# A change to a kernel

A Trainium2 kernel in raw Bass. Each change is traced through the code before it is run; then its result is given, and at the end why.

## The inputs

From the reference program:

~~~python
kernel_name = 'mk_perceiver_d1_seqx_r2_88ca54'
~~~

The reference program's inputs, by name, type and shape:

~~~text
x: float32 [8, 64, 512]
ctx_1024: float32 [8, 512, 512]
L0_xattn_w_cq: float32 [512]
L0_xattn_b_cq: float32 []
L0_xattn_w_c: float32 [512]
L0_xattn_b_c: float32 []
L0_xattn_w_q: float32 [512]
L0_xattn_b_q: float32 []
L0_xattn_W_l: float32 [512, 2048]
L0_xattn_b_l: float32 [512]
L0_attn_Wqkv_w: float32 [1536, 512]
L0_attn_Wqkv_b: float32 [1536]
L0_attn_conv_w: float32 [512, 512, 3]
L0_attn_conv_b: float32 [512]
L0_attn_out_w: float32 [512, 512]
L0_attn_out_b: float32 [512]
L0_ffn_gate_w: float32 [14, 512]
L0_ffn_w1: float32 [14, 512, 1024]
L0_ffn_b1: float32 [14, 1024]
L0_ffn_w2: float32 [14, 1024, 512]
L0_ffn_b2: float32 [14, 512]
~~~

## The kernel

This version passes the check below. Parts that the changes do not touch are left out, as marked.

~~~python
from contextlib import ExitStack
import concourse.bass as bass
from concourse import mybir
F32 = mybir.dt.float32
F32R = mybir.dt.float32r
I32 = mybir.dt.int32
U32 = mybir.dt.uint32
BF16 = mybir.dt.bfloat16
ALU = mybir.AluOpType
ACT = mybir.ActivationFunctionType
AX = mybir.AxisListType
P = 128
B, S = 8, 64
D = 512
Q = 512
KT = D // P
N = B * S
NT = N // P
H, DH = 16, 32
HR = P // DH
E, F = 14, 1024
FT = F // P
MAX_BLOCKS = E + (2 * N - 1) // P + 1
OVER = MAX_BLOCKS - E
MORE = N // P - 1
ROW_BLOCKS = E + E * MORE + 1
EPS = 1e-5
# ... lines 28 to 35 stand in the diff
    ctx = ExitStack()
    with ctx:
        def sb(name, shape, dt=F32):
            return ctx.enter_context(nc.sbuf_tensor(name, shape, dt))
        def overlaid(name, rounded_name, shape):
            with nc.sbuf_tensor(name, shape, F32) as plain:
                pass
            return plain, sb(rounded_name, shape, F32R)
        def sem(name):
            return ctx.enter_context(nc.semaphore(name))
        rows_dram = nc.dram_tensor("rows_dram", [ROW_BLOCKS * P, D], F32).ap()
        ident = sb("ident", [P, P])
        ones = sb("ones", [P, E * MORE])
        ones_bf = sb("ones_bf", [P, P], BF16); before_bf = sb("before_bf", [P, P], BF16)
        before = sb("before", [P, P])
        expert_row_i = sb("expert_row_i", [P, E], I32); over_row_i = sb("over_row_i", [P, OVER], I32)
        causal = sb("causal", [P, S])
        eps = sb("eps", [P, 1])
        ident_bf = sb("ident_bf", [P, P], BF16); zero_bf = sb("zero_bf", [P, P], BF16)
        causal_bf = sb("causal_bf", [P, 8, S], BF16)
        expert_row = sb("expert_row", [P, E])
        over_row = sb("over_row", [P, OVER])
        slot_row = before
        wcq = sb("wcq", [P, KT]); wq = sb("wq", [P, KT]); wc = sb("wc", [P, KT])
        scal = sb("scal", [P, 3]); bsum = sb("bsum", [P, 1])
# ... lines 61 to 67 stand in the diff
        xr = cT_r[:, :, :].rearrange("p a (u n) -> p (a u) n", n=KT * P).rearrange(
            "p (a u) (k n) -> p a u k n", a=2, n=P)
        w1, w1_lo = overlaid("w1", "w1_lo", [P, 2, KT * F])
        w2, w2_lo = overlaid("w2", "w2_lo", [P, 2, FT * D])
        wl = w2[:, :, :].rearrange("p a (k n) -> p (a k) n", n=D)
        w1_tiles = w1[:, :, :].rearrange("p a (k n) -> p (a k) n", n=D)
        conv = w1_tiles[:, KT:4 * KT, :]
        wo = wl[:, 2 * KT:3 * KT, :]
        wqkv, wqkv_lo = overlaid("wqkv", "wqkv_lo", [P, KT, 3 * D])
        q_hi = w1_lo[:, :, :].rearrange("p a (k n) -> p (a k) n", n=D)[:, 0:KT, :]
        k_hi, v_hi = (w2_lo[:, :, :].rearrange("p a (k n) -> p (a k) n", n=D)[:, KT * i:KT * (i + 1), :]
                      for i in range(2))
        qkv_hi = (q_hi, k_hi, v_hi)
        c_raw, c_hi = overlaid("c_raw", "c_hi", [P, KT, N])
        A1, w1_hi = overlaid("A1", "w1_hi", [P, 2 * 2 * KT * Q])
# ... lines 83 to 93 left out
        last_w, last_wT = (c_flat[:, at:at + 1024].rearrange("p (i t s) -> p i t s", i=2, t=NT) for at in (0, 1024))
        A2, A2r = overlaid("A2", "A2r", [P, 3 * KT * N + KT * B * (S + 2)])
        zero_rows = A2[:, 7680:8192]
        cwT = A2[:, 0:2048].rearrange("p (k n) -> p k n", k=KT)
        c2qT, ccT, cqT = (A2[:, at:at + D].rearrange("p (k n) -> p k n", k=KT) for at in (2048, 2560, 3072))
# ... lines 99 to 119 left out
        att_f, att_r = overlaid("att_f", "att_r", [P, 2 * Q])
        att = att_f[:, 0:Q]
        attT = att_f[:, Q:2 * Q].rearrange("p (k n) -> p k n", k=KT); c2q = sb("c2q", [P, D])
        slot_row_i = c2q[:, 0:P].bitcast(I32); last_w2 = c2q[:, P:2 * P]
        over_e, over_r = (c2q[:, at:at + E * MORE] for at in (2 * P, 2 * P + P // 2))
        over_e_i, over_r_i = over_e.bitcast(I32), over_r.bitcast(I32)
        st = sb("st", [P, NT, 6]); mv = sb("mv", [P, NT, 2])
        sd = sb("sd", [P, NT]); rstd = sb("rstd", [P, NT])
        nmax = sb("nmax", [P, NT]); asum = sb("asum", [P, NT]); arec = sb("arec", [P, NT])
        msum = sb("msum", [P, NT])
        mT = sb("mT", [1, 2, S]); mmax = sb("mmax", [1, 2]); msb = sb("msb", [1, 2])
        batt = sb("batt", [P, NT, 2]); q2cT = sb("q2cT", [P, KT, B])
        hmax = sb("hmax", [P, H]); hsum = sb("hsum", [P, 2, H]); hrec = sb("hrec", [P, 2, H])
        lg = sb("lg", [P, NT, E]); lgc = sb("lgc", [P, NT, E]); lneg = sb("lneg", [P, NT]); top2 = sb("top2", [P, NT, 2])
        lsum = sb("lsum", [P, NT])
# ... lines 135 to 141 stand in the diff
        slot = sb("slot", [P, E])
        slot_c = sb("slot_c", [P, 2, E]); key = sb("key", [P, E, MORE]); base_slot = sb("base_slot", [P, 2])
        slot_k = sb("slot_k", [P, 2, NT]); slot_i = sb("slot_i", [P, 2, NT], I32)
        rank = sb("rank", [P, 2]); rel = sb("rel", [P, 2, 2, NT]); early = sb("early", [P, 2, NT]); wgot = sb("wgot", [P, 2, NT]); late = sb("late", [P, 2, NT])
        G = 3 * FT // 4
        CH = G // 2
        c_hi_all = c_hi[:, :, :].rearrange("p k n -> p (k n)")
        w2_hi = [[A2r[:, 6144:7168], A2r[:, 7168:8192], wqkv_lo_flat[:, 4096:5120]],
                 [c_hi_all[:, 0:1024], c_hi_all[:, 1024:2048], wqkv_lo_flat[:, 5120:6144]]]
        h_hi = [v[:, 0:G * P].rearrange("p (f n) -> p f n", f=G) for v in (A2r[:, 1024:2048], att_r[:, :])]
        h_lo = A2r[:, 3072:5120].rearrange("p (u f n) -> p u f n", u=2, f=FT)[:, :, 0:G, :]
        c_hi_flat = c_hi[:, :, :].rearrange("p k n -> p (k n)")
        c_raw_flat = c_raw[:, :, :].rearrange("p k n -> p (k n)")
        ahead = [[wqkv_lo_flat[:, 0:F], wqkv_lo_flat[:, F:2 * F], A2r[:, 0:F], A2r[:, F:2 * F]],
                 [c_hi_flat[:, 0:F], c_hi_flat[:, F:2 * F],
                  w1_lo[:, 1, 2 * F:3 * F], w1_lo[:, 1, 3 * F:4 * F]]]
        ahead_raw = [[wqkv_flat[:, 0:F], wqkv_flat[:, F:2 * F], A2[:, 0:F], A2[:, F:2 * F]],
                     [c_raw_flat[:, 0:F], c_raw_flat[:, F:2 * F],
# ... lines 160 to 165 stand in the diff
        cnt = c2q[:, 3 * P:3 * P + NT * 2 * E].rearrange("p (t e) -> p t e", t=NT)
        blk_f = sb("blk_f", [P, 2, MAX_BLOCKS]); blk_i = sb("blk_i", [P, 2, MAX_BLOCKS], I32)
        steps = sb("steps", [P, 4])
        np_f = sb("np_f", [P, 4]); np_s = sb("np_s", [P, 2]); pairs_i = sb("pairs_i", [P, 2], I32)
        b1_sb = sb("b1_sb", [P, 2, FT])
        banks = ctx.enter_context(nc.psum_tensor("banks", [P, 8, 512], F32))
        pb = [banks[:, i, :] for i in range(8)]
        Z = pb[0:4]
        SC, TR, CQ, MI = pb[4:8]
        FB, PT, TB, PS, PO = pb[0:2], pb[2:4], pb[4], banks[:, 5:7, :], pb[7]
        LG = pb[6][:, 0:E]
        CNT = pb[5]
        HALF = (pb[4][:, 0:D // 2], pb[5][:, 0:D // 2])
        HP, HT, XT, YP = (pb[0:2], pb[2:4]), pb[4:6], pb[6], pb[7]
        XF = pb[2:4]
# ... lines 181 to 188 left out
        wqkv_in, conv_in, wo_in, params_in = map(sem, ("wqkv_in", "conv_in", "wo_in", "params_in"))
# ... lines 190 to 214 left out
        sel_ready, count_psum, wsel_ready, wselT_psum = map(sem, ("sel_ready", "count_psum", "wsel_ready", "wselT_psum"))
        slots_ready, blocks_ready, scattered = map(sem, ("slots_ready", "blocks_ready", "scattered"))
        zero_made, rows_zeroed = sem("zero_made"), sem("rows_zeroed")
# ... lines 218 to 224 left out
        y_taken = sem("y_taken")
# ... lines 226 to 233 left out
        def tile(n):
            return slice(n * P, (n + 1) * P)
# ... lines 236 to 256 left out
        def wl_half(i):
            at = KT * WL_ORDER[i // 2] + KT * (i % 2) // 2
            return slice(at, at + KT // 2)
        WL_ORDER = (0, 3, 1, 2)
# ... lines 261 to 268 left out
        def _(sp):
# ... lines 270 to 320 left out
            def load_half(b, half, arrived):
                u, at = b % 2, slice(2 * half * F, 2 * (half + 1) * F)
                sp.dma_start(w1[:, u, at].rearrange("p (k f) -> p k f", k=2),
# ... lines 324 to 367 left out
        def _(act):
# ... lines 369 to 376 left out
            def copy_cT(l, n):
                act.wait_ge(cT_psum, NT * l + n + 1)
                nc.scalar.activation((c_hi if l == 1 else cT)[:, :, tile(n)], turn_bank(l, n)[:, :].rearrange(
# ... lines 380 to 448 left out
            for n in range(1, NT):
                turn_weights(n)
                high_part(2, n - 1)
                exp_maxima(n)
                if n == 2:
                    for i in range(4):
                        high_qkv(i)
                copy_c2qT(n)
                high_part(1, n)
                high_part(3, n)
                if n >= 2:
                    copy_cT(1, n - 2)
# ... lines 461 to 467 stand in the diff
            def take(g):
                act.wait_ge(filled, g + 1)
                what, n = FILLS[g][0:2]
                bank = FB[g % 2]
                if what == "v":
                    nc.scalar.activation(vN[:, n, :], bank[:, :], ACT.Copy).then_inc(fill_taken, 1)
                    act.wait_ge(fill_taken, g + 1)
                    act.sem_inc(v_ready, 1)
                    return
                if what == "conv":
                    f = FILLS[g][2]
                    nc.scalar.activation(qT[:, f, 2 * P * n:2 * P * (n + 1)],
# ... lines 480 to 597 left out
            def high_w2(b, u, loaded):
                act.wait_ge(w2_in[u], loaded)
                for i in range(CH):
                    at = slice(2 * i * D, 2 * (i + 1) * D)
                    nc.scalar.activation(w2_hi[u][i], w2[:, u, at], ACT.Copy).then_inc(w2_high, 1)
            def store_first(b, u):
                act.wait_ge(y_taken, b + 2)
                act.dma_start(rows_dram[b * P:(b + 1) * P, :], ysb[:, u, :]).then_inc(y_free[u], 16)
            def store_y(b, u, turn=None):
                row = rows_of(act, b)
                if turn is not None:
                    act.wait_ge(y_psum, b + 3)
                    act.wait_ge(y_free[u], 16 * turn)
                    nc.scalar.activation(ysb[:, u, :], YP[:, :], ACT.Copy).then_inc(y_taken, 1)
                act.wait_ge(y_taken, b + 2)
# ... lines 613 to 647 left out
        def _(pool):
            nc.gpsimd.memset(ident[:, :], 0.0).then_inc(pool_step, 1)
# ... lines 650 to 652 left out
            nc.gpsimd.affine_select(out=ident[:, :], in_=ident[:, :], pattern=[[-1, P]], compare_op=ALU.not_equal,
                                    fill=1.0, base=0, channel_multiplier=1).then_inc(consts, 1)
            pool.wait_ge(consts, 1)
            nc.gpsimd.affine_select(out=before[:, :], in_=before[:, :], pattern=[[1, P]], compare_op=ALU.is_gt,
                                    fill=0.0, base=0, channel_multiplier=-1).then_inc(consts, 1)
            for j in range(2):
                pool.wait_ge(consts, 2 + j)
                v = causal[S * j:S * (j + 1), :]
                nc.gpsimd.affine_select(out=v, in_=v, pattern=[[-1, S]], compare_op=ALU.is_ge, fill=MASKED,
                                        base=0, channel_multiplier=1).then_inc(consts, 1)
            pool.wait_ge(consts, 4)
            nc.gpsimd.memset(ones[:, :], 1.0).then_inc(consts, 1)
            nc.gpsimd.memset(ones_bf[:, :], 1.0).then_inc(consts, 1)
            nc.gpsimd.memset(batt[:, :, :], 0.0).then_inc(consts, 1)
            nc.gpsimd.iota(expert_row_i[:, :], pattern=[[1, E]], base=0, channel_multiplier=0).then_inc(consts, 1)
# ... lines 668 to 680 stand in the diff
                pool.wait_ge(hrec_ready, m + 1)
                nc.gpsimd.tensor_tensor(prb[:, m % 2], prb[:, m % 2],
                                        hrec[:, m % 2, :].unsqueeze(2).to_broadcast([P, H, S]),
                                        ALU.mult).then_inc(pr_ready, 1)
            for i in range(4, 6):
                pool.wait_ge(qkv_high, i + 1)
                nc.gpsimd.tensor_tensor(wqkv_lo[:, :, sixth(i)], wqkv[:, :, sixth(i)],
                                        sixth_hi(i).bitcast(F32), ALU.subtract).then_inc(pool_low, 1)
            pool.wait_ge(z_psum, NT)
            pool.wait_ge(rows_zeroed, 16)
            for side in (0, S + 1):
                nc.gpsimd.memset(o_hi[:, :, :, side:side + 1].bitcast(F32), 0.0).then_inc(pads_ready, 1)
# ... lines 693 to 697 left out
            for m in range(2 * NT):
                if m == 2:
                    for i in range(4, 6):
                        pool.wait_ge(conv_high, i + 1)
                        tap, ks, tiles = conv_half(i)
                        nc.gpsimd.tensor_tensor(conv_lo[:, tiles, :], conv[:, tiles, :],
                                                conv_hi[tap][:, ks, :].bitcast(F32), ALU.subtract) \
# ... lines 705 to 738 left out
        def _(dve):
            step = [0]
            def link(ins):
                step[0] += 1
                ins.then_inc(dve_step, 1)
                dve.wait_ge(dve_step, step[0])
            def norm(n, by_scalar=False):
                link(nc.vector.bn_stats(st[:, n, :], x_res[:, n, :]))
                var, r, h = mv[:, n, 1:2], rstd[:, n:n + 1], sd[:, n:n + 1]
                if by_scalar:
# ... lines 749 to 751 left out
                    nc.vector.tensor_scalar(cn[:, n, :], x_res[:, n, :], mv[:, n, 0:1], r,
                                            ALU.subtract, ALU.mult).then_inc(normed, 1)
# ... lines 754 to 758 left out
                for _ in range(3):
                    link(nc.vector.tensor_scalar(h, r, r, var, ALU.mult, ALU.mult))
                    link(nc.vector.scalar_tensor_tensor(r, h, 3.0 * scale * scale, r, ALU.subtract, ALU.mult))
                    scale = -2.0 * scale ** 3
                link(nc.vector.tensor_scalar(r, r, 1.0 / scale, None, ALU.mult))
                nc.vector.tensor_scalar(cn[:, n, :], x_res[:, n, :], mv[:, n, 0:1], r,
                                        ALU.subtract, ALU.mult).then_inc(normed, 1)
            def norm_others():
# ... lines 767 to 775 left out
                for _ in range(3):
                    link(nc.vector.tensor_tensor(h, r, r, ALU.mult))
                    link(nc.vector.tensor_tensor(h, h, var, ALU.mult))
                    link(nc.vector.scalar_tensor_tensor(r, h, 3.0 * scale * scale, r, ALU.subtract, ALU.mult))
                    scale = -2.0 * scale ** 3
                link(nc.vector.tensor_scalar(r, r, 1.0 / scale, None, ALU.mult))
            def normalise(n):
                nc.vector.tensor_scalar(cn[:, n, :], x_res[:, n, :], mv[:, n, 0:1], rstd[:, n:n + 1],
                                        ALU.subtract, ALU.mult).then_inc(normed, 1)
# ... lines 785 to 802 left out
            def token_maxima(n):
# ... lines 804 to 806 left out
                nc.vector.tensor_tensor(mT[:, :, :], mT[:, :, :], mmax[:, :].unsqueeze(2).to_broadcast([1, 2, S]),
                                        ALU.subtract).then_inc(msub_ready, 1)
# ... lines 809 to 827 left out
            def low_part(part, n):
                dve.wait_ge(part_high[part], n + 1)
                nc.vector.tensor_tensor(pieces(part, n)[:, 1], source(part, n), pieces(part, n)[:, 0].bitcast(F32),
                                        ALU.subtract).then_inc(part_low[part], 1)
            def low_wl(i):
                dve.wait_ge(wl_high, i + 1)
                nc.vector.tensor_tensor(wl_lo[:, wl_half(i), :], wl[:, wl_half(i), :],
                                        wl_hi[:, wl_half(i), :].bitcast(F32), ALU.subtract).then_inc(wl_low, 1)
            def low_qkv(i):
                dve.wait_ge(qkv_high, i + 1)
                nc.vector.tensor_tensor(wqkv_lo[:, :, sixth(i)], wqkv[:, :, sixth(i)],
                                        sixth_hi(i).bitcast(F32), ALU.subtract).then_inc(qk_low, 1)
# ... lines 840 to 847 left out
                                        q2cT[:, :, 2 * n:2 * n + 2].unsqueeze(3).to_broadcast([P, KT, 2, S]),
                                        ALU.mult).then_inc(cqT_ready, 1)
            def times_c2q(n):
                dve.wait_ge(c2qT_ready, n + 1)
                nc.vector.tensor_tensor(ccT, c2qT, cT[:, :, tile(n)], ALU.mult).then_inc(cc_ready, 1)
            def add_z(n):
                dve.wait_ge(z_psum, n + 1)
                link(nc.vector.tensor_tensor(x_res[:, n, :], Z[n][:, :], x_res[:, n, :], ALU.add))
                norm(n)
            def low_c(n):
                dve.wait_ge(cT_ready, NT + n + 1)
                nc.vector.tensor_tensor(c_lo[:, :, tile(n)], turn_bank(1, n)[:, :].rearrange("p (k n) -> p k n", k=KT),
                                        c_hi[:, :, tile(n)].bitcast(F32), ALU.subtract).then_inc(c_low, 1)
# ... lines 861 to 866 stand in the diff
            norm_others()
            for n in range(1, NT):
                normalise(n)
            score_maxima(0)
            low_part(0, 1)
            dve.wait_ge(score_params_in, 16 * SCORE_PARAMS)
            link(nc.vector.tensor_reduce(bsum[:, :], scal[:, :], AX.X, ALU.add))
            token_sums(0)
            low_part(0, 2)
            widen(1)
            token_maxima(0)
            low_part(0, 3)
# ... lines 879 to 893 left out
            for n in range(1, NT):
# ... lines 895 to 903 left out
                    widen(3)
                if n == 2:
                    low_qkv(0)
                    low_qkv(1)
                times_batch_sum(n)
                low_part(1, n)
                times_c2q(n)
                low_part(3, n)
                if n + 1 < NT:
                    score_maxima(n + 1)
                    token_sums(n + 1)
                if n == 1:
# ... lines 916 to 921 stand in the diff
                if n >= 2:
                    low_c(n - 2)
            low_part(2, NT - 1)
            add_z(NT - 2)
            dve.wait_ge(consts, CONSTS)
            link(nc.vector.tensor_copy(ident_bf[:, :], ident[:, :]))
            link(nc.vector.tensor_copy(before_bf[:, :], before[:, :]))
            link(nc.vector.tensor_copy(causal_bf[:, :, :], causal[:, :].unsqueeze(1).to_broadcast([P, 8, S])))
            link(nc.vector.tensor_copy(expert_row[:, :], expert_row_i[:, :]))
            link(nc.vector.tensor_copy(over_row[:, :], over_row_i[:, :]))
            link(nc.vector.tensor_scalar(offset[:, :], expert_row[:, :], float(P), None, ALU.mult))
            link(nc.vector.tensor_scalar(beyond[:, :], expert_row[:, :], float(P * (MORE - 1)), float(P * (E - 1)),
                                         ALU.mult, ALU.add))
            link(nc.vector.tensor_scalar(level[:, :], over_row[:, 0:MORE], float(P), None, ALU.mult))
# ... lines 936 to 940 left out
            def softmax(m):
# ... lines 942 to 947 left out
                nc.vector.tensor_tensor(sco[:, u], scores, hmax[:, :].unsqueeze(2).to_broadcast([P, H, S]),
                                        ALU.subtract).then_inc(sub_ready, 1)
# ... lines 950 to 955 left out
            def take_out(m):
# ... lines 957 to 968 left out
                for w in range(2):
                    dve.wait_ge(o_ready, 2 * m + w + 1)
                    for hp in range(2):
                        k, b = w + 2 * hp, 2 * (n % 2)
                        at = 2 * P * w + P * hp
                        nc.vector.scalar_tensor_tensor(
                            o_lo[n // 2][:, k, b:b + 2, 1:S + 1],
                            out_bank(w)[:, at:at + P].rearrange("p (b s) -> p b s", b=2),
                            qkv_b[:, 2 * KT + k:2 * KT + k + 1],
                            o_hi[:, k, 2 * n:2 * n + 2, 1:S + 1].bitcast(F32), ALU.add, ALU.subtract).then_inc(o_low, 1)
            def low_conv(i):
                dve.wait_ge(conv_high, i + 1)
                tap, ks, tiles = conv_half(i)
                nc.vector.tensor_tensor(conv_lo[:, tiles, :], conv[:, tiles, :], conv_hi[tap][:, ks, :].bitcast(F32),
                                        ALU.subtract).then_inc(conv_low, 1)
# ... lines 984 to 986 left out
            def finish(n):
                dve.wait_ge(out_psum, n + 1)
                nc.vector.tensor_tensor(x_res[:, n, :], pb[(len(FILLS) + n) % 2][:, :], x_res[:, n, :], ALU.add) \
# ... lines 990 to 1027 left out
            def place(n):
                pos = cnt[:, n, 0:E]
                link(nc.vector.scalar_tensor_tensor(far[:, :], pos, float(P), beyond[:, :], ALU.is_ge, ALU.mult))
# ... lines 1031 to 1036 left out
            def place_rest():
# ... lines 1038 to 1042 left out
                link(nc.vector.scalar_tensor_tensor(a, pos, float(P), beyond[:, :].unsqueeze(1).to_broadcast(per),
# ... lines 1044 to 1050 left out
            def list_blocks():
                upto = cnt[:, NT - 1, E:2 * E]
                link(nc.vector.tensor_tensor(more[:, :, :], upto.unsqueeze(2).to_broadcast([P, E, MORE]),
                                             level[:, :].unsqueeze(1).to_broadcast([P, E, MORE]), ALU.is_gt))
                flat = [v[:, :, :].rearrange("p e q -> p (e q)") for v in (made, more, key)] + [over_e, over_r]
                link(nc.vector.tensor_tensor_scan(flat[0], ones[:, :], flat[1], 0.0, ALU.mult, ALU.add))
                for c in range(4):
                    link(nc.vector.tensor_scalar(np_f[:, c:c + 1], made[:, E - 1, MORE - 1:MORE], 2.0 * c, None,
                                                 ALU.is_gt))
                link(nc.vector.tensor_reduce(np_s[:, 0:1], np_f[:, :], AX.X, ALU.add))
                link(nc.vector.tensor_scalar(np_s[:, 1:2], np_s[:, 0:1], float(E // 2 - 1), None, ALU.add))
                link(nc.vector.tensor_scalar(np_s[:, 0:1], np_s[:, 0:1], float(E // 2), None, ALU.add))
# ... lines 1063 to 1070 left out
                link(nc.vector.tensor_scalar(blk_f[:, 1, E:MAX_BLOCKS], blk_f[:, 1, E:MAX_BLOCKS], -1.0,
                                             float(ROW_BLOCKS - 1), ALU.mult, ALU.add))
# ... lines 1073 to 1075 left out
            def find_last():
                dve.wait_ge(blocks_ready, 1)
                for c in range(2):
                    first = E - 2 + c
                    at = [blk_f[:, 1, first + i:first + i + 7:2] for i in (0, 2)]
                    base = base_slot[:, c:c + 1]
                    link(nc.vector.tensor_tensor(steps[:, :], at[1], at[0], ALU.subtract))
                    link(nc.vector.tensor_tensor(steps[:, :], steps[:, :], np_f[:, :], ALU.mult))
                    link(nc.vector.tensor_reduce(base, steps[:, :], AX.X, ALU.add))
                    link(nc.vector.tensor_scalar(base, base, float(P), float(P * first - 1), ALU.mult, ALU.add))
            def split_lo(b, u, parts, done=0):
                for i, k in enumerate(parts):
                    dve.wait_ge(hi_ready, KT * b + done + i + 1)
                    part = slice(k * F, (k + 1) * F)
                    nc.vector.tensor_tensor(w1_lo[:, u, part], w1[:, u, part], w1_hi[:, u, part].bitcast(F32),
                                            ALU.subtract).then_inc(lo_ready, 1)
            def split_lo_ahead(b, parts):
                for k in parts:
                    dve.wait_ge(hi_ready, KT * b + k + 1)
                    nc.vector.tensor_tensor(ahead[b][k], ahead_raw[b][k], ahead_hi[b][k].bitcast(F32),
                                            ALU.subtract).then_inc(lo_ready, 1)
            def take_xT(b, u):
# ... lines 1098 to 1100 left out
                turned = (XF[b] if isinstance(b, int) and b < 2 else XT)[:, :].rearrange("p (k n) -> p k n", k=KT)
                nc.vector.tensor_copy(xr[:, 0, u], turned).then_inc(xT_hi, 1)
                dve.wait_ge(xT_hi, b + 1)
                nc.vector.tensor_tensor(xr[:, 1, u], turned, xr[:, 0, u].bitcast(F32), ALU.subtract) \
# ... lines 1105 to 1169 left out
                if not isinstance(b, int) or b:
                    dve.wait_ge(hT_psum, b)
                for c in range(2):
                    nc.vector.tensor_copy(hpre[:, c * 512:(c + 1) * 512], HP[u][c][:, :]).then_inc(hpre_ready, 1)
            dve.wait_ge(lexp_done, 2 * NT)
            link(nc.vector.reciprocal(lsum[:, :], lsum[:, :]))
            link(nc.vector.tensor_tensor(top2[:, :, :], top2[:, :, :], lsum[:, :].unsqueeze(2)
                                         .to_broadcast([P, NT, 2]), ALU.mult))
            link(nc.vector.tensor_reduce(wsum[:, :], top2[:, :, :], AX.X, ALU.add))
            link(nc.vector.tensor_scalar(wsum[:, :], wsum[:, :], 1e-10, None, ALU.max))
            link(nc.vector.reciprocal(wsum[:, :], wsum[:, :]))
            link(nc.vector.tensor_tensor(wk[:, :, :], top2[:, :, :], wsum[:, :].unsqueeze(2)
# ... lines 1182 to 1188 stand in the diff
                    at = slice(2 * i * D, 2 * (i + 1) * D)
                    nc.vector.tensor_tensor(w2_lo[:, u, at], w2[:, u, at], w2_hi[u][i].bitcast(F32), ALU.subtract) \
                        .then_inc(w2_low, 1)
            def low_h(b, u):
                dve.wait_ge(h_high, b + 1)
                nc.vector.tensor_tensor(h_lo[:, u], hT[:, u, 0:G, :], h_hi[u].bitcast(F32), ALU.subtract) \
                    .then_inc(h_low, 1)
            def take_y(b, u, turn):
                dve.wait_ge(y_psum, b + 3)
                dve.wait_ge(y_free[u], 16 * turn)
                nc.vector.tensor_copy(ysb[:, u, :], YP[:, :]).then_inc(y_taken, 1)
            take_h(0, 0)
# ... lines 1201 to 1208 stand in the diff
            take_y(0, 0, 1)
            find_last()
            take_h(2, 0)
            split_lo(3, 1, range(KT))
            take_xT(3, 1)
            take_y(1, 1, 1)
            for count, n in ((h_low, 2), (w2_low, 2 * CH)):
                dve.sem_inc(count, n)
            low_w2(2, 0)
            low_h(2, 0)
            take_h(3, 1)
            pairs = pair_count(dve)
            with dve.Fori(2, pairs) as i:
                for u in range(2):
                    take_xT(2 * i + u, u)
                    split_lo(2 * i + u, u, range(KT))
                    low_w2(2 * i + u - 1, 1 - u)
                    low_h(2 * i + u - 1, 1 - u)
                    take_h(2 * i + u, u)
# ... lines 1228 to 1239 stand in the diff
                    link(nc.vector.tensor_scalar(last_w[:, i, n, :], slot_row[:, :], rel[:, i, 0, n:n + 1],
                                                 wk[:, n, 0:1], ALU.is_equal, ALU.mult))
                    link(nc.vector.tensor_scalar(last_w2[:, :], slot_row[:, :], rel[:, i, 1, n:n + 1], wk[:, n, 1:2],
                                                 ALU.is_equal, ALU.mult))
                    ins = nc.vector.tensor_tensor(last_w[:, i, n, :], last_w[:, i, n, :], last_w2[:, :], ALU.add)
                    if n < NT - 1:
                        link(ins)
                ins.then_inc(last_ready, 1)
                dve.wait_ge(last_ready, i + 1)
            take_y(2 * last, 0, last + 1)
            for i in range(2):
# ... lines 1251 to 1256 stand in the diff
                                                    cn[:, n, :], ALU.mult, ALU.add))
            def close(n):
                y = got[:, n, 0, :]
                dve.wait_ge(last_psum, n + 1)
                link(nc.vector.tensor_tensor(y, pb[n][:, :], cn[:, n, :], ALU.add))
                nc.vector.tensor_scalar(y, y, CLIP, -CLIP, ALU.min, ALU.max).then_inc(clipped, 1)
            for n in range(NT):
                add_gathered(n, 0)
                add_gathered(n, 1)
            for n in range(NT - 1):
                close(n)
            close(NT - 1)
# ... lines 1269 to 1272 left out
        def _(pe):
            mm = nc.tensor.matmul
            def transposes(bank, src):
                for k in range(KT):
                    ins = nc.tensor.transpose(bank[:, tile(k)], src[:, tile(k)], ident[:, :])
# ... lines 1278 to 1282 left out
            def scores(n):
# ... lines 1284 to 1287 left out
                for k in range(KT):
                    for j in range(2):
                        ins = mm(SC[S * j:S * (j + 1), :], cwT[:, k, n * P + S * j:n * P + S * (j + 1)],
                                 ctxT[:, j, k, :], start=(k == 0), stop=(k == KT - 1))
                ins.then_inc(s_psum, 1)
            def project(n, part, ks=range(KT)):
                pe.wait_ge(part_low[part], n + 1)
                high, low = pieces(part, n)[:, 0], pieces(part, n)[:, 1]
                for k in ks:
                    if n == 0 and k % 2 == 0:
                        pe.wait_ge(wl_low, 2 * WL_ORDER.index(part) + k // 2 + 1)
                    at = KT * part + k
                    mm(Z[n][:, :], high[:, k, :], wl_hi[:, at, :], start=(part == 0 and k == 0), stop=False)
                    mm(Z[n][:, :], high[:, k, :], wl_lo[:, at, :], start=False, stop=False)
                    ins = mm(Z[n][:, :], low[:, k, :], wl_hi[:, at, :], start=False,
# ... lines 1303 to 1306 left out
            def row_terms(n):
# ... lines 1308 to 1311 left out
                for k in range(KT):
                    ins = mm(MI[:, 0:1], cT[:, k, tile(n)], wc[:, k:k + 1], start=(k == 0), stop=(k == KT - 1))
                ins.then_inc(r_psum, 1)
            def turn_weights(n):
# ... lines 1316 to 1320 left out
                nc.tensor.transpose(MI[0:1, P:2 * P], msum[:, n:n + 1], ident[:, :]).then_inc(mT_psum, 1)
            def attend(n):
# ... lines 1323 to 1328 left out
                for k in range(KT):
                    for j in range(2):
                        ins = mm(CQ[S * j:S * (j + 1), :], attT[:, k, S * j:S * (j + 1)], ctxN[:, j, k, :],
                                 start=(k == 0), stop=(k == KT - 1))
                ins.then_inc(cq_psum, 1)
            def turn_shares(n):
                pe.wait_ge(mn_ready, n + 1)
                nc.tensor.transpose(MI[:, 2 * P:2 * P + 1], mT[:, :, :].rearrange("n j s -> n (j s)"),
                                    ident[0:1, 0:1]).then_inc(mn_psum, 1)
            def batch_sums(n):
                pe.wait_ge(batt_ready, 2 * n + 2)
                for k in range(KT):
                    ins = mm(MI[:, Q2C + 2 * k:Q2C + 2 * k + 2], cn[:, n, tile(k)], batt[:, n, :],
# ... lines 1342 to 1381 left out
            def fill(*slot):
# ... lines 1383 to 1387 left out
                if what == "qk":
# ... lines 1389 to 1391 left out
                    for i in range(2):
                        f = slot[2] + i
                        onto = bank[:, 2 * P * i:2 * P * (i + 1)]
                        for k in range(KT):
                            w_hi = qkv_hi[f // KT][:, k, tile(f % KT)]
                            mm(onto, w_hi, c_hi[:, k, tokens], start=(k == 0), stop=False)
                            mm(onto, w_hi, c_lo[:, k, tokens], start=False, stop=False)
                            ins = mm(onto, wqkv_lo[:, k, tile(f)], c_hi[:, k, tokens], start=False,
                                     stop=(k == KT - 1))
                elif what == "v":
                    pe.wait_ge(c_low, n + 1)
                    pe.wait_ge(pool_low, 2)
                    for k in range(KT):
                        mm(bank[:, :], c_hi[:, k, tile(n)], v_hi[:, k, :], start=(k == 0), stop=False)
                        mm(bank[:, :], c_hi[:, k, tile(n)], wqkv_lo[:, k, 2 * D:3 * D], start=False, stop=False)
                        ins = mm(bank[:, :], c_lo[:, k, tile(n)], v_hi[:, k, :], start=False,
                                 stop=(k == KT - 1))
                else:
# ... lines 1410 to 1416 left out
                    for tap in CONV_ORDER:
                        for k in range(KT):
                            w_hi = conv_hi[tap][:, k, tile(f)]
                            high = o_hi[:, k, 4 * n:4 * n + 4, tap:tap + S]
                            mm(onto, w_hi, high, start=(tap == CONV_ORDER[0] and k == 0), stop=False)
                            mm(onto, w_hi, o_lo[n][:, k, :, tap:tap + S], start=False, stop=False)
                            ins = mm(onto, conv_lo[:, KT * tap + k, tile(f)], high, start=False,
                                     stop=(tap == CONV_ORDER[-1] and k == KT - 1))
                ins.then_inc(filled, 1)
            def scores(m, half):
                n = m % NT
                if half == 0:
# ... lines 1429 to 1435 left out
                    for b in range(2):
                        mm(PS[:, b, :], ident_bf[:, :], causal_bf[:, :, :].rearrange("p h k -> p (h k)"),
                           start=True, stop=False, skip_group_check=True)
                else:
                    pe.wait_ge(half_scored, m + 1)
                for c in range(KT):
                    for b in range(2):
                        r = 2 * half + b
                        for j in range(2):
                            rows = slice(DH * r, DH * (r + 1))
                            cols = slice(n * P + S * j, n * P + S * (j + 1))
                            at = 2 * P * half + S * c
                            ins = mm(PS[S * j:S * (j + 1), b, at:at + S], qT[rows, c, cols],
                                     kT[rows, c, cols], start=False, stop=True, skip_group_check=True)
                ins.then_inc(sc_psum if half else half_scored, 1)
            def values(m):
# ... lines 1452 to 1454 left out
                for g in range(2 * HR):
                    ins = nc.tensor.transpose(PT[g // 4][:, tile(g % 4)],
                                              prb[:, m % 2, 2 * g:2 * g + 2, :].rearrange("p h k -> p (h k)"),
                                              ident[:, :])
                ins.then_inc(pT_psum, 1)
            def outputs(m):
# ... lines 1461 to 1469 left out
                for hp in range(2):
                    for j in range(2):
                        for r in range(HR):
                            for w in range(2):
                                h = HR * (2 * hp + w) + r
                                v = vN if w == j else vX
                                at = 2 * P * w + P * hp + S * j
                                ins = mm(out_bank(w)[DH * r:DH * (r + 1), at:at + S],
# ... lines 1478 to 1481 left out
            def out_project(n):
# ... lines 1483 to 1490 left out
                for k in range(KT):
                    ins = mm(FB[g % 2][:, :], cT[:, k, tile(n)], wo[:, k, :], start=(k == 0), stop=(k == KT - 1))
# ... lines 1493 to 1499 left out
            def gate_logits(n):
# ... lines 1501 to 1504 left out
                for k in range(KT):
                    ins = mm(LG, cT[:, k, tile(n)], gate[:, k, :], start=(k == 0), stop=(k == KT - 1))
                ins.then_inc(lg_psum, 1)
            def counts(n):
# ... lines 1509 to 1513 left out
                for i, own in enumerate((before_bf, ones_bf)):
                    at = i * E
                    if n:
                        mm(CNT[:, at:at + E], ones_bf[:, :], sel_before[:, n, :], start=True, stop=False)
                    ins = mm(CNT[:, at:at + E], own[:, :], sel[:, n, :], start=(n == 0), stop=True)
# ... lines 1519 to 1566 left out
            def dispatch(n, e):
                pe.wait_ge(spread_ready, n + 1)
                if n == 0 and e == 0:
                    pe.wait_ge(pT_ready, 4 * NT)
                    for i in range(2):
                        mm(XF[i][:, :], zero_bf[:, :], causal_bf[:, :, :].rearrange("p h k -> p (h k)"),
                           start=True, stop=False, skip_group_check=True)
                for k in range(KT):
                    ins = mm(XF[e][:, tile(k)], cn[:, n, tile(k)], spread_rows[e][:, n, :],
                             start=False, stop=(n == NT - 1), skip_group_check=True)
# ... lines 1577 to 1612 left out
            def turn_x(b, u, loaded):
                pe.wait_ge(xg_in[u], loaded)
                pe.wait_ge(xT_ready, b)
                transposes(XT, xg[:, u, :]).then_inc(xT_psum, 1)
            def hidden(b, u, order=range(KT), done=0):
# ... lines 1618 to 1621 left out
                for i, k in enumerate(order):
# ... lines 1623 to 1626 left out
                    low = ahead[b][k] if first else w1_lo[:, u, part]
                    for c in range(2):
                        at = slice(c * 512, (c + 1) * 512)
                        mm(HP[u][c][:, :], xr[:, 0, u, k, :], high[:, at], start=(i == 0), stop=False)
                        mm(HP[u][c][:, :], xr[:, 0, u, k, :], low[:, at], start=False, stop=False)
                        ins = mm(HP[u][c][:, :], xr[:, 1, u, k, :], high[:, at], start=False,
# ... lines 1633 to 1636 left out
            def turn_hidden(b):
# ... lines 1638 to 1640 left out
                for f in range(FT):
                    ins = nc.tensor.transpose(HT[f // 4][:, tile(f % 4)], hpre[:, tile(f)], ident[:, :])
                ins.then_inc(hT_psum, 1)
            def output(b, u, loaded, between=None):
                pe.wait_ge(gelu_done, b + 1)
                pe.wait_ge(w2_in[u], loaded)
                if not isinstance(b, int) or b:
                    pe.wait_ge(y_taken, b + 1)
                if isinstance(b, int):
                    for f in range(FT):
                        ins = mm(YP[:, :], hT[:, u, f, :], w2[:, u, f * D:(f + 1) * D],
# ... lines 1652 to 1655 left out
            def split_output(onto, b, u, at, width, between=None):
                for f in range(G, FT):
                    mm(onto, hT[:, u, f, :], w2[:, u, f * D + at:f * D + at + width], start=(f == G), stop=False)
# ... lines 1659 to 1661 left out
                for f in range(G):
                    if f % 2 == 0:
                        pe.wait_ge(w2_low, CH * b + f // 2 + 1)
                    cols = slice(f * D + at, f * D + at + width)
                    own = slice(f % 2 * D + at, f % 2 * D + at + width)
                    mm(onto, h_hi[u][:, f, :], w2_hi[u][f // 2][:, own], start=False, stop=False)
                    mm(onto, h_hi[u][:, f, :], w2_lo[:, u, cols], start=False, stop=False)
                    ins = mm(onto, h_lo[:, u, f, :], w2_hi[u][f // 2][:, own], start=False, stop=(f == G - 1))
                return ins
            pe.sem_inc(y_psum, 2)
            hidden(0, 0)
            pe.wait_ge(count_taken, NT)
            hidden(1, 1, range(2)).then_inc(part_taken, 1)
            turn_hidden(0)
# ... lines 1676 to 1682 stand in the diff
            turn_x(2, 0, 16)
            turn_hidden(1)
            hidden(2, 0, (2, 3, 0, 1))
            turn_x(3, 1, 16)
            output(1, 1, 16)
            turn_hidden(2)
            hidden(3, 1)
            pairs = pair_count(pe)
            with pe.Fori(2, pairs) as i:
                for u in range(2):
                    turn_x(2 * i + u, u, 16 * i)
                    output(2 * i + u - 2, u, 16 * i)
                    turn_hidden(2 * i + u - 1)
                    hidden(2 * i + u, u)
            last = pe.value_load(pairs_i[0:1, 1:2], min_val=E // 2 - 1, max_val=MAX_BLOCKS // 2 - 1)
            output(2 * last, 0, 16 * last + 16, lambda: turn_hidden(2 * last + 1))
            for i in range(2):
                pe.wait_ge(last_ready, i + 1)
                for n in range(NT):
                    ins = nc.tensor.transpose((XT, HP[0][0])[i][:, tile(n)], last_w[:, i, n, :], ident[:, :])
                ins.then_inc(lastT_psum, 1)
# ... lines 1704 to 1710 stand in the diff
                for f in range(FT):
                    at = f * D + c * D // 2
                    ins = mm(HALF[c], hT[:, 1, f, :], w2[:, 1, at:at + D // 2], start=(f == 0), stop=(f == FT - 1))
                ins.then_inc(half_psum, 1)
            pe.wait_ge(y_taken, 2 * last + 2)
            for n in range(NT):
                mm(pb[n][:, :], last_wT[:, 0, n, :], ysb[:, 0, :], start=False, stop=False, skip_group_check=True)
                for c in range(2):
                    if n == 0:
                        pe.wait_ge(half_taken, c + 1)
                    half = slice(c * D // 2, (c + 1) * D // 2)
                    ins = mm(pb[n][:, half], last_wT[:, 1, n, :], ysb[:, 1, half], start=False, stop=True,
                             skip_group_check=True)
                ins.then_inc(last_psum, 1)
_NAMES = ["x", "ctx", "ctxT", "wcqT", "wqT", "wcT", "b_cq", "b_c", "b_q", "wlT", "b_l", "wqkvT", "qkv_bT", "convT",
          "conv_bT", "woT", "out_b", "gateT", "w1", "b1T", "w2", "b2"]
def kernel(x, ctx_1024, L0_xattn_w_cq, L0_xattn_b_cq, L0_xattn_w_c, L0_xattn_b_c, L0_xattn_w_q, L0_xattn_b_q,
# ... lines 1728 to 1734 left out
    laid = {
# ... lines 1736 to 1748 left out
        "w2": L0_ffn_w2, "b2": L0_ffn_b2,
# ... lines 1750 to 1760 left out
~~~

## The check

Each version is built for the chip and then run in the instruction-level simulator with its race detector on. The run must end, and the outputs must be finite and agree with the reference within bounds. A version can fail by a data race, a semaphore race, a deadlock, NaN or inf, wrong values, a read of memory that it has not written, or a refusal by the build. The simulator fills memory that was never written with NaN and refuses most reads of bytes that still belong to an earlier tile. The race detector takes semaphore waits and drains, with what follows from them, as order. Queue order serves between TensorE's matmuls and transposes, except in the row-tile case below; on another engine it does not order a compute instruction's write after an earlier compute instruction's read, whatever the distance. It also counts as data races, when nothing orders them, two engines on one PSUM bank and 32-partition quadrant, reads included; two matmuls from different row tiles of one tiling mode into one bank and quadrant; and two Pool instructions in which different Q7 cores both read or both write the same 16 partitions, the cores being counted from each operand's start partition. A wait on an engine's compute instruction covers its earlier compute instructions. Most reads of SBUF or PSUM bytes last written under another tensor's name are refused, padding included.

## Change 1, to the kernel above

~~~diff
--- before.py
+++ after.py
@@ -28,8 +28,9 @@
 MASKED = -1e30
 CLIP = 100.0
 CONSTS = 9
+ROWS3 = 64 + E
 SCORE_PARAMS = 4
-PARAMS = 6
+PARAMS = 8
 Q2C = 300
 SCALE = float(DH) ** -0.5
 def perceiver_kernel(nc, t, out):
@@ -61,7 +62,7 @@
         qkv_b = sb("qkv_b", [P, 3 * KT]); conv_b = sb("conv_b", [P, KT])
         gate = sb("gate", [P, KT, E])
         bl_row = sb("bl_row", [P, D]); ob_row = sb("ob_row", [P, D])
-        b2_sb = sb("b2_sb", [E, D])
+        b2_sb, b2_r = overlaid("b2_sb", "b2_r", [ROWS3, D])
         x_res = sb("x_res", [P, NT, D])
         cn, cn_hi = overlaid("cn", "cn_hi", [P, NT, D])
         cT, cT_r = overlaid("cT", "cT_r", [P, KT, N])
@@ -135,7 +136,7 @@
         top = sb("top", [P, NT, 8]); topi = sb("topi", [P, NT, 8], U32); topf = sb("topf", [P, NT, 2])
         wsum = sb("wsum", [P, NT]); wk = sb("wk", [P, NT, 2])
         oh = sb("oh", [P, 2, NT, E]); wsel = sb("wsel", [P, NT, E])
-        wtmp = sb("wtmp", [P, NT, E]); wselT = sb("wselT", [E, NT, P])
+        wtmp = sb("wtmp", [P, NT, E]); wselT = sb("wselT", [ROWS3, NT, P], F32R)
         sel = sb("sel", [P, NT, E], BF16); sel_before = sb("sel_before", [P, NT, E], BF16)
         offset = sb("offset", [P, E]); beyond = sb("beyond", [P, E]); level = sb("level", [P, MORE])
         more = sb("more", [P, E, MORE]); made = sb("made", [P, E, MORE]); far = sb("far", [P, E])
@@ -160,6 +161,7 @@
                       w1[:, 1, 2 * F:3 * F], w1[:, 1, 3 * F:4 * F]]]
         ahead_hi = [[wqkv_lo_flat[:, (2 + k) * F:(3 + k) * F] for k in range(KT)],
                     [w1_lo[:, 0, 0:F], w1_lo[:, 0, F:2 * F], w1_hi[:, 1, 2 * F:3 * F], w1_hi[:, 1, 3 * F:4 * F]]]
+        wsel3 = att_f[:, 0:NT * ROWS3].rearrange("p (t e) -> p t e", t=NT)
         spread_rows = (attT[:, :, :], att[:, :].rearrange("p (t n) -> p t n", t=NT))
         slots_c = A2[:, 4096:4096 + 2 * (NT - 1) * E].rearrange("p (c t e) -> p c t e", c=2, t=NT - 1)
         bm, bv = (A2[:, at:at + OVER * E * MORE].rearrange("p (o i) -> p o i", o=OVER) for at in (4096, 4608))
@@ -461,7 +463,7 @@
                 if n + 1 < NT:
                     exp_scores(n + 1)
                 if n == NT - 2:
-                    act.wait_ge(zero_made, 1)
+                    act.wait_ge(zero_made, 2)
                     act.dma_start(rows_dram.rearrange("(b p) d -> p b d", p=P),
                                   zero_rows.unsqueeze(1).to_broadcast([P, ROW_BLOCKS, D])).then_inc(rows_zeroed, 16)
             high_part(2, NT - 1)
@@ -668,13 +670,16 @@
             pool.wait_ge(consts, CONSTS - 1)
             nc.gpsimd.iota(over_row_i[:, :], pattern=[[1, OVER]], base=1, channel_multiplier=0).then_inc(consts, 1)
             nc.gpsimd.memset(zero_rows, 0.0).then_inc(zero_made, 1)
+            nc.gpsimd.memset(b2_sb[:, :], 0.0).then_inc(zero_made, 1)
             pool.wait_ge(s_psum, 1)
             for dst, src in ((qkv_b, "qkv_bT"), (conv_b, "conv_bT")):
                 pool.dma_start(dst[:, :], t[src]).then_inc(params_in, 16)
             pool.dma_start(bl_row[:, :], t["b_l"].to_broadcast([P, D])).then_inc(params_in, 16)
             pool.dma_start(ob_row[:, :], t["out_b"].to_broadcast([P, D])).then_inc(params_in, 16)
             pool.dma_start(gate[:, :, :], t["gateT"].rearrange("(k p) e -> p k e", p=P)).then_inc(params_in, 16)
-            pool.dma_start(b2_sb[:, :], t["b2"]).then_inc(params_in, 16)
+            pool.wait_ge(zero_made, 2)
+            for i in range(3):
+                pool.dma_start(b2_sb[32 * i:32 * i + E, :], t["b2"]).then_inc(params_in, 16)
             for u in range(2):
                 pool.dma_start(b1_sb[:, u, :], t["b1T"][u]).then_inc(b1_in[u], 16)
             def norm_probabilities(m):
@@ -861,6 +866,12 @@
             def add_bias(n):
                 dve.wait_ge(normed, n + 1)
                 link(nc.vector.tensor_tensor(x_res[:, n, :], x_res[:, n, :], bl_row[:, :], ALU.add))
+            def split_b2():
+                low, spare = b2_sb[32:32 + E, :], c_hi[32:32 + E, 0, :]
+                link(nc.vector.tensor_copy(spare, low))
+                link(nc.vector.tensor_tensor(b2_r[32:32 + E, :], low, spare.bitcast(F32), ALU.subtract))
+                for at in (0, 64):
+                    link(nc.vector.tensor_copy(b2_r[at:at + E, :], b2_sb[at:at + E, :]))
             low_wl(0)
             low_part(0, 0)
             low_wl(1)
@@ -916,6 +927,7 @@
                     dve.wait_ge(params_in, 16 * PARAMS)
                     for i in range(NT):
                         add_bias(i)
+                    split_b2()
                 if n == 2:
                     low_qkv(2)
                     low_qkv(3)
@@ -1182,7 +1194,12 @@
                                          .to_broadcast([P, NT, 2]), ALU.mult))
             link(nc.vector.tensor_tensor(wtmp[:, :, :], oh[:, 0], wk[:, :, 0:1].to_broadcast([P, NT, E]), ALU.mult))
             link(nc.vector.tensor_tensor(wsel[:, :, :], oh[:, 1], wk[:, :, 1:2].to_broadcast([P, NT, E]), ALU.mult))
-            nc.vector.tensor_tensor(wsel[:, :, :], wsel[:, :, :], wtmp[:, :, :], ALU.add).then_inc(wsel_ready, 1)
+            link(nc.vector.memset(wsel3, 0.0))
+            for at in (0, 32, 64):
+                ins = nc.vector.tensor_tensor(wsel3[:, :, at:at + E], wsel[:, :, :], wtmp[:, :, :], ALU.add)
+                if at < 64:
+                    link(ins)
+            ins.then_inc(wsel_ready, 1)
             def low_w2(b, u):
                 for i in range(CH):
                     dve.wait_ge(w2_high, CH * b + i + 1)
@@ -1201,8 +1218,10 @@
             list_blocks()
             take_h(1, 1)
             dve.wait_ge(wselT_psum, 1)
-            nc.vector.tensor_copy(wselT[:, :, :], XT[0:E, :].rearrange("e (t n) -> e t n", t=NT)) \
-                .then_inc(y_taken, 1)
+            turned = XT[0:ROWS3, :].rearrange("e (t n) -> e t n", t=NT)
+            link(nc.vector.tensor_copy(wselT[:, :, :], turned))
+            nc.vector.tensor_tensor(wselT[64:ROWS3, :, :], turned[64:ROWS3], wselT[64:ROWS3, :, :].bitcast(F32),
+                                    ALU.subtract).then_inc(y_taken, 1)
             split_lo(2, 0, range(2, KT))
             split_lo(2, 0, range(2), 2)
             take_xT(2, 0)
@@ -1228,12 +1247,6 @@
             last = dve.value_load(pairs_i[0:1, 1:2], min_val=E // 2 - 1, max_val=MAX_BLOCKS // 2 - 1)
             for c in range(2):
                 link(nc.vector.tensor_scalar(rel[:, c], slot_k[:, :, :], base_slot[:, c:c + 1], None, ALU.subtract))
-                link(nc.vector.tensor_scalar(early[:, :, :], rel[:, c], 0.5, None, ALU.is_lt))
-                link(nc.vector.tensor_scalar(wgot[:, :, :], rel[:, c], float(P) + 0.5, None, ALU.is_gt))
-                link(nc.vector.tensor_tensor(early[:, :, :], early[:, :, :], wgot[:, :, :], ALU.add))
-                weight = wk[:, :, :].rearrange("p t c -> p c t") if c == 0 else late[:, :, :]
-                link(nc.vector.tensor_tensor(late[:, :, :], early[:, :, :], weight, ALU.mult))
-            link(nc.vector.tensor_copy(wgot[:, :, :], late[:, :, :]))
             dve.wait_ge(y_psum, 2 * last + 2)
             for i in range(2):
                 for n in range(NT):
@@ -1251,6 +1264,13 @@
                 dve.wait_ge(lastT_psum, i + 1)
                 nc.vector.tensor_copy(last_wT[:, i], (XT, HP[0][0])[i][:, :].rearrange("p (t n) -> p t n", t=NT)) \
                     .then_inc(last_taken, 1)
+            for c in range(2):
+                link(nc.vector.tensor_scalar(early[:, :, :], rel[:, c], 0.5, None, ALU.is_lt))
+                link(nc.vector.tensor_scalar(wgot[:, :, :], rel[:, c], float(P) + 0.5, None, ALU.is_gt))
+                link(nc.vector.tensor_tensor(early[:, :, :], early[:, :, :], wgot[:, :, :], ALU.add))
+                weight = wk[:, :, :].rearrange("p t c -> p c t") if c == 0 else late[:, :, :]
+                ins = nc.vector.tensor_tensor((late, wgot)[c][:, :, :], early[:, :, :], weight, ALU.mult)
+                link(ins)
             def add_gathered(n, c):
                 dve.wait_ge(y_gathered[n][c], 16)
                 link(nc.vector.scalar_tensor_tensor(cn[:, n, :], got[:, n, c, :], wgot[:, c, n:n + 1],
@@ -1676,7 +1696,7 @@
             hidden(1, 1, range(2, KT), 2)
             pe.wait_ge(wsel_ready, 1)
             for n in range(NT):
-                ins = nc.tensor.transpose(XT[0:E, tile(n)], wsel[:, n, :], ident[:, :])
+                ins = nc.tensor.transpose(XT[0:ROWS3, tile(n)], wsel3[:, n, :], ident[:, :])
             ins.then_inc(wselT_psum, 1)
             output(0, 0, 16)
             pe.wait_ge(y_taken, 1)
@@ -1704,7 +1724,7 @@
             for n in (1, 2, 3, 0):
                 if n == 0:
                     pe.wait_ge(last_taken, 2)
-                mm(pb[n][:, :], wselT[:, n, :], b2_sb[:, :], start=True, stop=False, skip_group_check=True)
+                mm(pb[n][:, :], wselT[:, n, :], b2_r[:, :], start=True, stop=False, skip_group_check=True)
             pe.wait_ge(gelu_done, 2 * last + 2)
             pe.wait_ge(w2_in[1], 16 * last + 16)
             for c in range(2):
~~~

### Trace

1. Hunks in order.
- Constants: ROWS3 = 64 + 14 = 78, PARAMS 6 → 8.
- b2: `b2_sb, b2_r = overlaid(...)`, 78 rows of F32 and F32R on the same bytes.
- `wselT` becomes [78, NT, P] F32R.
- `wsel3` is a view of att_f, columns 0:312.
- ACT waits zero_made ≥ 2 before the DMA that zeroes the DRAM rows.
- Pool: memset of b2_sb, then three DMAs into rows 0, 32 and 64.
- DVE: `split_b2`, using c_hi[32:46, 0, :] as spare, called in trip n == 1.
- DVE: memset of wsel3 and three adds into it.
- DVE: wselT copy, then a subtract in rows 64:78.
- DVE: the early/wgot/late work moves after the last_wT copies.
- PE: transposes of wsel3 into XT[0:78].
- PE: the bias matmul reads `b2_r[:, :]`.

2. Semaphore counts. Pool DMAs on params_in are qkv_b, conv_b, bl_row, ob_row, gate = 5, plus three for b2 = 8. That matches PARAMS = 8, so `dve.wait_ge(params_in, 16 * PARAMS)` means 128 and needs all of them. zero_made gets 1 from zero_rows and 1 from b2_sb. The ACT wait of 2 and the Pool wait of 2 are both reachable, and neither memset depends on what ACT does after its wait. The memset and the three DMAs overlap in rows 0:14, 32:46 and 64:78; `pool.wait_ge(zero_made, 2)` orders them.

3. split_b2 by hand. low = b2_sb[32:46], spare = c_hi[32:46, 0, 0:512]. The first copy writes the rounded b2 to spare under c_hi. The next instruction reads low and spare, both starting at partition 32 (one quadrant), and writes b2_r[32:46] = b2 − rounded b2. It writes in place over low element by element, with the same pattern and the same element size. Then for at = 0 and 64: b2_r[0:14] and b2_r[64:78] get the rounded b2. Each is linked. All reads of b2_sb are of bytes written by DMA under b2_sb, and the params_in wait covers them.

4. Is the spare free? It occupies the bytes of c_raw. The printed writer `copy_cT(1, n - 2)` comes at ACT trip n = 2 and needs cT_psum for the second turn. The printed `add_z(NT - 2)` after the loop suggests that the earlier add_z calls come in later trips, but those lines are left out, as are some of the uses of c_raw. Nothing printed shows a clash.

5. wsel3. NT × 78 = 312 columns, within 1024. The memset covers all 78 columns of each tile, and the adds go to 0:14, 32:46 and 64:78; both are under att_f, and the transpose reads under att_f. The links order memset and adds, and the last add raises wsel_ready, for which PE waits. Its bytes overlap spread_rows[1]. The memset follows dispatch in the algorithm, though the ordering lines are left out. h_hi[1] = att_r over the same bytes is first written for block 3, whose gelu needs turn_hidden(3). PE issues that after these transposes, and matmuls complete in program order. So that write cannot come early.

6. wselT. Transposing 128 × 78 gives XT[0:78, 128 columns], four tiles filling 512 columns, one bank. The copy reads PSUM rows 0:78, all written, the gaps being zeros. The second instruction reads PSUM rows 64:78 and wselT rows 64:78, linked, and writes w − round(w). Only one input is in PSUM, which is legal for VectorE. wselT is therefore fully written under its own name, gaps included. y_taken is still incremented once, and only after the second instruction, so PE cannot reuse XT early by that count.

7. Arithmetic intended by the three groups: round(w)·round(b2) + round(w)·(b2 − round b2) + (w − round w)·round(b2). That is sound for a split product. The gap rows would contribute 0·0.

8. Who writes every row that the matmul reads? The line is `mm(pb[n][:, :], wselT[:, n, :], b2_r[:, :], start=True, ...)`. b2_r[:, :] is rows 0 to 77. Writes under b2_r are:
- rows 32:46, by the subtract;
- rows 0:14, by the copy at 0;
- rows 64:78, by the copy at 64.

Left over are rows 14:32 (18 rows) and 46:64 (18 rows). Their only writer is `nc.gpsimd.memset(b2_sb[:, :], 0.0)`, which is under the name b2_sb. `overlaid` allocates b2_sb, closes it, and opens b2_r on the space as a separate tensor. The bytes are zero, but they were last written under another tensor's name.

9. Does something close that? The check refuses such a read, padding included. A `.bitcast(F32)` view would keep the name b2_r, but the memset does not use one. By contrast, the printed o_hi pads are cleared through `o_hi[...].bitcast(F32)`, under the name that is later read. The loop `for at in (0, 64)` copies only `at:at + E`. A left-out line could in principle write the gaps, but the diff shows no such addition, and b2_r is a name that the diff introduces. The read stands refused on the first bias matmul, n = 1.

10. Remaining places. The moved gather weights: for c = 0, early and wgot are built from rel[:, 0] and late = early·wk. For c = 1, wgot is scratch, then becomes early·late. Each instruction is linked, and `add_gathered` reads wgot afterwards. rel is made for both c before the move, and nothing printed in between writes rel. The values equal those of the old code. Both operands of the bias matmul are F32R, and its contraction is over 78 partitions from partition 0 on both sides. In bytes per partition b2 stays 2 KiB and wselT stays 2 KiB.

11. Weighing. The counts, the split product and the weights trace clean; the orders over c_hi and att_f rest partly on unseen lines. The gap rows of b2_r are met on every schedule, since the matmul always reads all 78 rows and 36 of them hold data written as b2_sb. The forecast is a refused read at the first `b2_r[:, :]` matmul.

Verdict before the run: it reads memory that it has not written, or goes out of bounds (chance of passing: 8 in 100).

### Result

The version read memory that it had not written, or went out of bounds.

~~~text
RuntimeError: Attempt to read data for sbuf tensor b2_r (id: 31) accessed memory that's potentially conflicting with
  - b2_sb (line 42, 
~~~

## Trying a fix

Step 8 found this fault. The message names `b2_r` as the tensor read and `b2_sb` as the conflicting name; it is cut after "line 42,". Rows 14:32 and 46:64 need their zeros written as `b2_r`. Clearing through its F32 view supplies that without touching `split_b2`.

~~~diff
--- before.py
+++ after.py
@@ -671,5 +671,5 @@
             nc.gpsimd.iota(over_row_i[:, :], pattern=[[1, OVER]], base=1, channel_multiplier=0).then_inc(consts, 1)
             nc.gpsimd.memset(zero_rows, 0.0).then_inc(zero_made, 1)
-            nc.gpsimd.memset(b2_sb[:, :], 0.0).then_inc(zero_made, 1)
+            nc.gpsimd.memset(b2_r[:, :].bitcast(F32), 0.0).then_inc(zero_made, 1)
             pool.wait_ge(s_psum, 1)
             for dst, src in ((qkv_b, "qkv_bT"), (conv_b, "conv_bT")):
~~~

The gap rows are now last written as `b2_r`. The three DMAs still overwrite the 14-row groups as `b2_sb` after `zero_made` reaches 2, so `split_b2` reads the name it expects and rewrites those groups as `b2_r`. Counts and space are unchanged, and the pads of `o_hi` are cleared in the same form. The remaining risk is a race over `c_hi` or `att_f` in lines left out, which the refused read may have hidden. Chance of passing: 84 in 100.

The patched version passed the check.

The run confirms that the refused read is gone and that no race over `c_hi` or `att_f` lay behind it in the simulator; the patched version was not run on a chip. The patch only quiets the check: the same Pool instruction writes the same zeros to the same bytes, under another name. It adds no order and gives up no part of the change. No other printed line needs mending.

## Why change 1 failed

The rule that decides the case is the check's own: most reads of SBUF or PSUM bytes last written under another tensor's name are refused, padding included, and this matmul's read of `b2_r` is one of them. Before the change `b2_sb` was one plain tensor of E rows, filled whole by DMA and read by the matmul under that same name, so it had neither a second name nor gap rows.

Only the checker objects: the code memsets those bytes to 0.0, and the later waits on `zero_made` and `params_in` order that before the matmul. No version was run on a chip.

The trace in hindsight. The trace's forecast was right, and by the right cause, found in steps 8 and 9. Recounted, 5 + 3 = 8 DMAs against PARAMS = 8 and 4 × 78 = 312 columns hold. Steps 4 and 5 rested partly on left-out lines about `c_raw` and `spread_rows`; the patched version keeps both accesses unchanged, so its pass settles those doubts for the check.

To carry over. When a change gives a buffer two overlaid names and widens the read to padding rows, find the last writer of every row that is read and the name it writes under; a zero fill under the other name does not count for this check.
